# A change to a kernel

A Trainium2 kernel in Tile for eight cores. Each change is traced through the code before it is run; then its result is given, and at the end why.

## The inputs

From the reference program:

~~~python
kernel_name = 'mk_xattn_seq_d1_seqx_r4_edb9d5'
~~~

The reference program's inputs, by name, type and shape, before any split over the cores:

~~~text
x: bfloat16 [8, 256, 256]
ctx_1024: bfloat16 [8, 256, 256]
mask_BxSxS2_fk0: bfloat16 [8, 256, 256]
L0_xattn_Wq: bfloat16 [256, 256]
L0_xattn_bq: bfloat16 [256]
L0_xattn_Wk: bfloat16 [256, 256]
L0_xattn_bk: bfloat16 [256]
L0_xattn_Wv: bfloat16 [256, 256]
L0_xattn_bv: bfloat16 [256]
L0_xattn_Wo: bfloat16 [256, 256]
L0_xattn_bo: bfloat16 [256]
L0_xattn_Wg: bfloat16 [256, 256]
L0_xattn_bg: bfloat16 [256]
L0_xattn_W1: bfloat16 [1024, 256]
L0_xattn_b1: bfloat16 [1024]
L0_xattn_W2: bfloat16 [256, 1024]
L0_xattn_b2: bfloat16 [256]
L0_xattn_g1: bfloat16 [256]
L0_xattn_be1: bfloat16 [256]
L0_xattn_g2: bfloat16 [256]
L0_xattn_be2: bfloat16 [256]
~~~

## The kernel

This version passes the check below.

~~~python
from contextlib import ExitStack
import concourse.bass as bass
import concourse.tile as tile
from concourse import mybir
from concourse.masks import make_identity
from concourse.libnrt import CoreAddress, get_dma_mask_from_physical
from concourse.replica_groups import logical_to_physical_core_id
F32 = mybir.dt.float32
BF = mybir.dt.bfloat16
ACT = mybir.ActivationFunctionType
ALU = mybir.AluOpType
ENG = mybir.EngineType
PFX = "L0_xattn_"
GROUPS = [list(range(8))]
LOW, MIN_RC, MAX_RC = 1.0e-34, 1.0e-34, 1.0e33
SHIFT = -74.0
def mask_to_rank0(rank):
    return get_dma_mask_from_physical(logical_to_physical_core_id(rank, 0), logical_to_physical_core_id(0, 0))
def input_shard_spec():
    b = (("core_a", "core_b", "hbm"), None, None)
    return {"x": b, "ctx_1024": b, "mask_BxSxS2_fk0": b}
def kernel(tc, ins, outs):
    nc = tc.nc
    out = outs[0]
    W = {k: ins[PFX + k] for k in ("Wq", "bq", "Wk", "bk", "Wv", "bv", "Wo", "bo", "Wg", "bg", "W1", "b1", "W2", "b2", "g1", "be1", "g2", "be2")}
    with ExitStack() as st:
        cp = st.enter_context(tc.sbuf_pool(name="const", bufs=1))
        wk = st.enter_context(tc.sbuf_pool(name="work", bufs=2))
        pp = st.enter_context(tc.sbuf_pool(name="pexp", bufs=4))
        ps = st.enter_context(tc.psum_pool(name="ps", bufs=1))
        res = cp.tile([128, 2, 256], BF, name="res")
        with tc.manual_schedule(engines={ENG.Pool, ENG.PE, ENG.Activation, ENG.DVE}):
            last, good, redo = compute(nc, tc, ins, W, cp, wk, pp, ps, res)
        tc.hold_ready_signals(GROUPS, behind=last.ins)
        res2 = cp.tile([128, 2, 256], BF, name="res2")
        ok = nc.values_load(good[0:1, 0:1], min_val=0, max_val=1)
        with tc.If(ok < 1):
            redo(res2)
        fine = nc.values_load(good[0:1, 0:1], engines=(ENG.Pool, ENG.SP), min_val=0, max_val=1)
        with tc.If(fine < 1):
            nc.sync.dma_start(out=res[:], in_=res2[:])
        every = [cp.tile([128, 8, 256], BF, name=f"every{s}") for s in range(2)]
        n_inc = sum(bin(mask_to_rank0(r)).count("1") for r in range(1, 8))
        with tc.collective(replica_groups=GROUPS, shared_outs=[e[:] for e in every], sems=2) as cc:
            for s in range(2):
                for arm in tc.SwitchCoreId([ENG.Pool, ENG.SP], n=512):
                    rank = arm.logical % 8
                    if rank == 0:
                        if s == 0:
                            cc.wait_entry_barrier(synchronizes=[e[:] for e in every])
                        nc.sync.dma_start(out=out[0, s * 128:(s + 1) * 128, :], in_=res[:, s, :])
                        cc.wait_inc(cc.sems[s], n_inc, acquire=[every[s][:]])
                        nc.sync.dma_start(out=out[1:8, s * 128:(s + 1) * 128, :].rearrange("b p d -> p b d"), in_=every[s][:, 1:8, :])
                    else:
                        base = arm.logical - rank
                        tp = logical_to_physical_core_id(base, arm.node_id_4)
                        tgt = CoreAddress.from_physical(tp)
                        cc.remote_dma(every[s][:, rank, :], res[:, s, :], remote_sem=cc.sems[s], pid=tgt.pnc, routing_id=tgt.rid,
                                      dma_engine_mask=get_dma_mask_from_physical(arm.pa.phys, tp))
def compute(nc, tc, ins, W, cp, wk, pp, ps, res):
    V, A, P, T = nc.vector, nc.scalar, nc.gpsimd, nc.tensor
    mm = T.matmul
    x_sb = cp.tile([128, 2, 256], BF, name="x_sb")
    nc.sync.dma_start(out=x_sb[:, 0, :], in_=ins["x"][0, :128, :])
    A.dma_start(out=x_sb[:, 1, :], in_=ins["x"][0, 128:, :])
    m_sb = cp.tile([128, 2, 256], BF, name="m_sb")
    nc.sync.dma_start(out=m_sb[:], in_=ins["mask_BxSxS2_fk0"][0].rearrange("(s p) t -> p s t", p=128))
    A.preload_act_table_set("natural_log_exp_and_others")
    WT = {}
    for n, src, kk, oo in (("Wq", W["Wq"][:, :], 2, 256), ("Wk", W["Wk"][:, :], 2, 256), ("Wv", W["Wv"][:, :], 2, 256), ("Wo", W["Wo"][:, :], 2, 256),
                           ("ctx", ins["ctx_1024"][0], 2, 256), ("Wg", W["Wg"][:, :], 2, 256), ("W1", W["W1"][:, :], 2, 1024), ("W2", W["W2"][:, :], 8, 256)):
        WT[n] = cp.tile([128, kk, oo], BF, name=n + "T")
        nc.sync.dma_start_transpose(out=WT[n][:], in_=src)
    count = [0]
    def bank(i, shape, dt, name):
        count[0] += 1
        return ps.tile(shape, dt, name=f"{name}_{count[0]}", offset=2048 * i)
    z = cp.tile([128, 128], BF, name="z")
    V.memset(z[:], 0.0)
    def keep_busy(n, b=0, w=4):
        wps = bank(b, [128, w, 128], F32, "wps")
        for _ in range(n):
            mm(wps[:], lhsT=z[:], rhs=z[:, None, :].to_broadcast([128, w, 128]), start=True, stop=True)
    keep_busy(6)
    keep_busy(1, 0, 2)
    ident = cp.tile([128, 128], BF, name="ident")
    iot = cp.tile([128, 8], mybir.dt.int32, name="iot")
    P.iota(iot[:], pattern=[[-16, 8]], base=0, channel_multiplier=1)
    make_identity(nc, ident[:])
    par = [cp.tile([6 - 2 * g, 128], BF, name=f"par{g}") for g in range(2)]
    bt = cp.tile([128, 1792], BF, name="bt")
    V.memset(bt[:], 0.0)
    BO = {"bv": 0, "bo": 256, "b2": 512, "b1": 768}
    rows = {"g1": (0, 0), "be1": (0, 2), "bq": (0, 4), "g2": (1, 0), "be2": (1, 2)}
    def load_par(n):
        g, r = rows[n]
        P.dma_start(out=par[g][r:r + 2, :], in_=W[n][:].rearrange("(k p) -> k p", p=128))
    def load_bias(n):
        P.dma_start(out=bt[0:1, BO[n]:BO[n] + W[n].shape[0]], in_=W[n][:].rearrange("(o d) -> o d", o=1))
    va = cp.tile([128, 2, 16, 17], BF, name="va")
    for n in ("g1", "be1", "bq"):
        load_par(n)
    load_bias("bv")
    load_bias("bo")
    P.dma_start(out=bt[1:2, 256:512], in_=W["bg"][:].rearrange("(o d) -> o d", o=1))
    load_par("g2")
    load_par("be2")
    load_bias("b1")
    load_bias("b2")
    P.memset(va[:, :, :, 16:17], 1.0)
    low = cp.tile([128, 16, 17], BF, name="low")
    P.memset(low[:], 0.0)
    P.memset(low[0:1, :, 16:17], LOW)
    big = cp.tile([128, 128], BF, name="big")
    mneg = cp.tile([128, 2, 256], BF, name="mneg")
    P.tensor_scalar(big[:], ident[:], 4.0e9, None, op0=ALU.mult)
    P.tensor_scalar(mneg[:], m_sb[:], -1.0, None, op0=ALU.add)
    pm = cp.tile([128, 8], F32, name="pm")
    ge = cp.tile([128, 8], F32, name="ge")
    V.tensor_scalar(ge[:], iot[:], 0, None, op0=ALU.is_ge)
    V.tensor_scalar(pm[:], iot[:], 15, None, op0=ALU.is_le)
    V.tensor_tensor(pm[:], pm[:], ge[:], op=ALU.mult)
    c_neg1e9 = cp.tile([128, 1], F32, name="c_neg1e9")
    V.memset(c_neg1e9[:], -1.0e9)
    c_eps = cp.tile([128, 1], F32, name="c_eps")
    V.memset(c_eps[:], 1e-5)
    ones = cp.tile([128, 128], BF, name="ones")
    V.memset(ones[:], 1.0)
    pmx = [cp.tile([128, 4, 128], BF, name=f"pmx{i}") for i in range(2)]
    A.activation(pmx[1][:], pm[:, 4:8, None].to_broadcast([128, 4, 128]), ACT.Identity)
    V.tensor_copy(pmx[0][:], pm[:, 0:4, None].to_broadcast([128, 4, 128]))
    sel2 = cp.tile([128, 128], BF, name="sel2")
    def bias(ps, n):
        mm(ps, lhsT=sel2[:], rhs=bt[:, BO[n]:BO[n] + 256], start=True, stop=False)
    def biasT(ps, n, o, first):
        mm(ps, lhsT=bt[:, BO[n] + o:BO[n] + o + 128], rhs=sel2[:, :ps.shape[-1]], start=first, stop=False)
    mv = cp.tile([128, 2, 2], F32, name="mv1")
    st1 = cp.tile([128, 2, 6], F32, name="st1")
    rstd1 = cp.tile([128, 2, 1], F32, name="rstd1")
    def ln1_stats(s):
        V.bn_stats(st1[:, s, :], x_sb[:, s, :])
    def ln1_aggr(s):
        V.bn_aggr(mv[:, s, :], st1[:, s, :])
        A.activation(rstd1[:, s, :], mv[:, s, 1:2], ACT.Ln, bias=c_eps[:], scale=1.0)
        A.activation(rstd1[:, s, :], rstd1[:, s, :], ACT.Exp, scale=-0.5)
    ln1_stats(0)
    V.tensor_scalar(sel2[:], iot[:, 0:1].to_broadcast([128, 128]), 1, None, op0=ALU.is_le)
    ln1_aggr(0)
    ln1_stats(1)
    ln1_aggr(1)
    wT = cp.tile([128, 2, 256], BF, name="wT")
    mT_ps = bank(4, [128, 2, 256], BF, "mT_ps")
    for q in range(2):
        for t in range(2):
            T.transpose(mT_ps[:, t, q * 128:(q + 1) * 128], m_sb[:, q, t * 128:(t + 1) * 128], ident[:])
    w0 = cp.tile([128, 2], BF, name="w0")
    prm = [cp.tile([128, 6 - 2 * g], F32, name=f"prm{g}") for g in range(2)]
    pps = [None, None]
    def tr_prm(g):
        n = par[g].shape[0]
        pps[g] = bank(5 - g, [128, n], BF, "pps")
        T.transpose(pps[g][:], par[g][:], ident[:n, :n])
    def make_prm(g):
        V.tensor_copy(prm[g][:], pps[g][:])
    def col(n, i):
        g, r = rows[n]
        return prm[g][:, r + i:r + i + 1]
    keep_busy(1, 0, 2)
    xh = cp.tile([128, 2, 256], BF, name="xh")
    psT = [[bank(6 - 4 * s + k, [128, 128], BF, "psT") for k in range(2)] for s in range(2)]
    xnT = cp.tile([128, 2, 256], BF, name="xnT")
    qT = cp.tile([128, 2, 256], BF, name="qT")
    kT = cp.tile([128, 2, 256], BF, name="kT")
    qm = cp.tile([128, 2, 16, 128], BF, name="qm")
    def ln1(s):
        V.tensor_scalar(xh[:, s, :], x_sb[:, s, :], mv[:, s, 0:1], rstd1[:, s, :], op0=ALU.subtract, op1=ALU.mult)
        for k in range(2):
            T.transpose(psT[s][k][:], xh[:, s, k * 128:(k + 1) * 128], ident[:])
    def ln1_evac(s):
        A.activation(xnT[:, 0, s * 128:(s + 1) * 128], psT[s][0][:], ACT.Identity, bias=col("be1", 0), scale=col("g1", 0))
        V.tensor_scalar(xnT[:, 1, s * 128:(s + 1) * 128], psT[s][1][:], col("g1", 1), col("be1", 1), op0=ALU.mult, op1=ALU.add)
    def proj(o, n, m, ss=slice(0, 256)):
        for k in range(2):
            mm(o, lhsT=WT[n][:, k, m * 128:(m + 1) * 128], rhs=xnT[:, k, ss], start=(k == 0), stop=(k == 1))
    ln1(0)
    V.tensor_scalar(w0[:], mT_ps[:, :, 0], 1.0, 1.0e-6, op0=ALU.is_ge, op1=ALU.max)
    A.activation(wT[:], mT_ps[:], ACT.Exp, bias=c_neg1e9[:], scale=1.0e9)
    zs = bank(0, [128, 1], F32, "zs")
    xs = bank(1, [128, 2], F32, "xs")
    rz = cp.tile([128, 1], F32, name="rz")
    g1z = cp.tile([128, 2], F32, name="g1z")
    xm = cp.tile([128, 2], BF, name="xm")
    for t in range(2):
        mm(zs[:], lhsT=ones[:], rhs=w0[:, t:t + 1], start=(t == 0), stop=(t == 1))
    tr_prm(0)
    ln1(1)
    make_prm(0)
    for k in range(2):
        for t in range(2):
            mm(xs[:, k:k + 1], lhsT=xh[:, t, k * 128:(k + 1) * 128], rhs=w0[:, t:t + 1], start=(t == 0), stop=(t == 1))
    V.reciprocal(rz[:], zs[:])
    ln1_evac(0)
    V.tensor_scalar(g1z[:], prm[0][:, 0:2], rz[:], -1.0, op0=ALU.mult, op1=ALU.mult)
    ln1_evac(1)
    V.tensor_tensor(g1z[:], xs[:], g1z[:], op=ALU.mult)
    V.tensor_tensor(xm[:], g1z[:], prm[0][:, 2:4], op=ALU.subtract)
    q00 = bank(0, [128, 128], F32, "q")
    q01 = bank(6, [128, 128], F32, "q")
    q1 = bank(7, [128, 256], F32, "q")
    k0 = bank(1, [128, 256], F32, "k")
    k1 = bank(4, [128, 256], F32, "k")
    km = bank(5, [128, 2], F32, "km")
    proj(q00[:], "Wq", 0, slice(0, 128))
    for h in range(0, 4, 2):
        V.scalar_tensor_tensor(qm[:, 0, h:h + 2, :], q00[:, None, :].to_broadcast([128, 2, 128]), col("bq", 0),
                               pm[:, h:h + 2, None].to_broadcast([128, 2, 128]), op0=ALU.add, op1=ALU.mult)
    proj(k0[:], "Wk", 0)
    for m2 in range(2):
        for k in range(2):
            mm(km[:, m2:m2 + 1], lhsT=WT["Wk"][:, k, m2 * 128:(m2 + 1) * 128], rhs=xm[:, k:k + 1], start=(k == 0), stop=(k == 1))
    proj(q01[:], "Wq", 0, slice(128, 256))
    proj(q1[:], "Wq", 1)
    proj(k1[:], "Wk", 1)
    vps = bank(5, [128, 2, 256], F32, "v_")
    def make_v(t):
        bias(vps[:, t, :], "bv")
        for k in range(2):
            mm(vps[:, t, :], lhsT=xnT[:, k, t * 128:(t + 1) * 128], rhs=WT["Wv"][:, k, :], start=False, stop=(k == 1))
    def make_qm(s, h, n, eng=V):
        return eng.tensor_tensor(qm[:, s, h:h + n, :], qT[:, h // 8, None, s * 128:(s + 1) * 128].to_broadcast([128, n, 128]), pmx[h % 8 // 4][:, :n, :], op=ALU.mult)
    nkm = cp.tile([128, 2], F32, name="nkm")
    A.activation(nkm[:], km[:], ACT.Identity)
    A.activation(kT[:, 0, :], k0[:], ACT.Identity, bias=nkm[:, 0:1], scale=1.0)
    A.activation(qT[:, 0, 0:128], q00[:], ACT.Identity, bias=col("bq", 0), scale=1.0)
    A.activation(qT[:, 0, 128:256], q01[:], ACT.Identity, bias=col("bq", 0), scale=1.0)
    V.tensor_scalar(qT[:, 1, :], q1[:], col("bq", 1), None, op0=ALU.add)
    scs, pvs, pw = {}, {}, {}
    ON_PE = (7,)
    def scores(c):
        s, c4 = c // 4, c % 4
        m = c4 // 2
        scs[c] = bank(2 * (c % 2), [128, 2, 512], F32, "sc")
        for t in range(2):
            o = scs[c][:, t, :].rearrange("p (h s) -> p h s", h=4)
            tt = slice(t * 128, (t + 1) * 128)
            if c == 0:
                continue
            mm(o, lhsT=kT[:, m, tt], rhs=qm[:, s, 4 * c4:4 * c4 + 4, :], start=True, stop=(c not in ON_PE))
            if c in ON_PE:
                mm(o, lhsT=mneg[:, s, tt], rhs=big[:, None, :].to_broadcast([128, 4, 128]), start=False, stop=True)
        if c == 0:
            for h in range(0, 4, 2):
                for t in range(2):
                    o = scs[c][:, t, :].rearrange("p (h s) -> p h s", h=4)
                    mm(o[:, h:h + 2, :], lhsT=kT[:, 0, t * 128:(t + 1) * 128], rhs=qm[:, 0, h:h + 2, :], start=True, stop=True)
    def expo(c):
        pw[c] = pp.tile([128, 2, 4, 128], BF, name="p")
        A.activation(pw[c][:].rearrange("p t h s -> p t (h s)"), scs[c][:], ACT.Exp, bias=SHIFT, scale=0.25)
    def mul(c):
        s = c // 4
        if c in ON_PE:
            return
        w = pp.tile([128, 2, 4, 128], BF, name="pw")
        V.tensor_tensor(w[:], pw[c][:], wT[:, :, None, s * 128:(s + 1) * 128].to_broadcast([128, 2, 4, 128]), op=ALU.mult)
        pw[c] = w
    def pv0(s):
        pvs[s] = bank(6 + s, [128, 16, 17], F32, "pv")
        mm(pvs[s][:], lhsT=sel2[:], rhs=low[:], start=True, stop=False)
    def pvm(c):
        s, c4 = c // 4, c % 4
        for j in range(4):
            h = 4 * c4 + j
            for t in range(2):
                mm(pvs[s][:, h, :], lhsT=pw[c][:, t, j, :], rhs=va[:, t, h, :], start=False, stop=(c4 == 3 and j == 3 and t == 1))
    X = [{}, {}]
    def pre(s, half):
        ss = slice(s * 128, (s + 1) * 128)
        if half == 0:
            X[s]["pr"] = bank(4 + s, [128, 256], F32, "pr")
            bias(X[s]["pr"][:], "bo")
            mm(X[s]["pr"][:], lhsT=ident[:], rhs=x_sb[:, s, :], start=False, stop=False)
        else:
            for k in range(2):
                mm(X[s]["pr"][:], lhsT=WT["ctx"][:, k, ss], rhs=WT["Wg"][:, k, :], start=False, stop=False)
    def norm(s):
        o = X[s]["o"] = wk.tile([128, 16, 16], BF, name="o")
        rc = wk.tile([128, 16, 1], F32, name="rc")
        V.reciprocal(rc[:], pvs[s][:, :, 16:17])
        X[s]["rc"] = rc
        V.tensor_tensor(o[:], pvs[s][:, :, 0:16], rc[:].to_broadcast([128, 16, 16]), op=ALU.mult)
    def oT(s):
        oT_ps = X[s]["oT_ps"] = bank(6, [128, 2, 128], BF, "oT_ps")
        of = X[s]["o"][:].rearrange("p h d -> p (h d)")
        for k in range(2):
            T.transpose(oT_ps[:, k, :], of[:, k * 128:(k + 1) * 128], ident[:])
    def oT_evac(s):
        t = X[s]["oT"] = wk.tile([128, 2, 128], BF, name="oT")
        V.tensor_copy(t[:], X[s]["oT_ps"][:])
    def wo(s):
        for k in range(2):
            mm(X[s]["pr"][:], lhsT=X[s]["oT"][:, k, :], rhs=WT["Wo"][:, k, :], start=False, stop=(k == 1))
    def stats(s):
        st6 = wk.tile([128, 6], F32, name="st6")
        V.bn_stats(st6[:], X[s]["pr"][:])
        X[s]["mv"] = wk.tile([128, 2], F32, name="mv2")
        V.bn_aggr(X[s]["mv"][:], st6[:])
    def rstd(s):
        r = X[s]["rstd"] = wk.tile([128, 1], F32, name="rstd")
        A.activation(r[:], X[s]["mv"][:, 1:2], ACT.Ln, bias=c_eps[:], scale=1.0)
        A.activation(r[:], r[:], ACT.Exp, scale=-0.5)
    def t2(s):
        t = X[s]["t2"] = wk.tile([128, 256], F32, name="t2")
        A.activation(t[:], X[s]["pr"][:], ACT.Identity)
    def t2h(s):
        t = X[s]["t2h"] = wk.tile([128, 256], BF, name="t2h")
        V.tensor_scalar(t[:], X[s]["pr"][:], X[s]["mv"][:, 0:1], X[s]["rstd"][:], op0=ALU.subtract, op1=ALU.mult)
    def lT(s):
        X[s]["lT_ps"] = [bank(2 + k, [128, 128], BF, "lT")[:] for k in range(2)]
        for k in range(2):
            T.transpose(X[s]["lT_ps"][k], X[s]["t2h"][:, k * 128:(k + 1) * 128], ident[:])
    def lT_evac(s):
        l = X[s]["lT"] = [wk.tile([128, 128], BF, name=f"lTs{k}") for k in range(2)]
        A.activation(l[0][:], X[s]["lT_ps"][0], ACT.Identity, bias=col("be2", 0), scale=col("g2", 0))
        V.tensor_scalar(l[1][:], X[s]["lT_ps"][1], col("g2", 1), col("be2", 1), op0=ALU.mult, op1=ALU.add)
    def ffn1_bias(s, which=(0, 1)):
        n = X[s]["n"] = 2 if s == 0 else 4
        per = 8 // n
        h = X[s].setdefault("hp", {})
        hT = X[s].setdefault("hT", {})
        for i in which:
            b = (0, 1)[i] if s == 0 else (4, 6, 0, 1)[i]
            h[i] = bank(b, [128, per, 128], F32, "hp")[:]
            hT[i] = wk.tile([128, per, 128], BF, name=f"hT{s}_{i}")
            for j in range(per):
                biasT(h[i][:, j, :], "b1", (i * per + j) * 128, j == 0)
    def ffn1(s, i):
        n = X[s]["n"]
        for j in range(8 // n):
            f = i * 8 // n + j
            for k in range(2):
                mm(X[s]["hp"][i][:, j, :], lhsT=WT["W1"][:, k, f * 128:(f + 1) * 128], rhs=X[s]["lT"][k][:], start=False, stop=(j == 8 // n - 1 and k == 1))
    def relu(s, i, on_act):
        if on_act:
            A.activation(X[s]["hT"][i][:], X[s]["hp"][i], ACT.Relu)
        else:
            V.tensor_scalar(X[s]["hT"][i][:], X[s]["hp"][i], 0.0, None, op0=ALU.max)
    def ffn2_bias(s):
        X[s]["yo"] = bank(7 - 5 * s, [128, 256], F32, "yo")
        bias(X[s]["yo"][:], "b2")
    def ffn2(s, i, last):
        n = X[s]["n"]
        for j in range(8 // n):
            f = i * 8 // n + j
            mm(X[s]["yo"][:], lhsT=X[s]["hT"][i][:, j, :], rhs=WT["W2"][:, f, :], start=False, stop=(j == 8 // n - 1 and last))
    def final(s, res=res):
        V.tensor_tensor(res[:, s, :], X[s]["yo"][:], X[s]["t2"][:], op=ALU.add)
    off = cp.tile([128, 2, 16], BF, name="off")
    good = cp.tile([1, 1], mybir.dt.int32, name="good")
    def check(s):
        r = X[s]["rc"][:].rearrange("p h o -> p (h o)")
        c = wk.tile([128, 16], F32, name="clamped")
        P.tensor_scalar(c[:], r, MIN_RC, MAX_RC, op0=ALU.max, op1=ALU.min)
        P.tensor_tensor(off[:, s, :], c[:], r, op=ALU.subtract)
    def verdict():
        n = bank(7, [1, 32], F32, "n")
        mm(n[:], lhsT=ones[:, 0:1], rhs=off[:].rearrange("p s h -> p (s h)"), start=True, stop=True)
        tot = wk.tile([1, 1], F32, name="tot")
        V.tensor_reduce(tot[:], n[:], axis=mybir.AxisListType.X, op=ALU.add)
        V.tensor_scalar(good[:], tot[:], 0.0, None, op0=ALU.is_equal)
    def redo(res2):
        bk = wk.tile([2, 128], BF, name="bk")
        nc.sync.dma_start(out=bk[:], in_=W["bk"][:].rearrange("(k p) -> k p", p=128))
        bps = bank(0, [128, 2], BF, "bps")
        T.transpose(bps[:], bk[:], ident[:2, :2])
        bkc = wk.tile([128, 2], F32, name="bkc")
        V.tensor_copy(bkc[:], bps[:])
        kf = wk.tile([128, 2, 256], BF, name="kf")
        for m in range(2):
            k_ = bank(1 + m, [128, 256], F32, "kf")
            for k in range(2):
                mm(k_[:], lhsT=WT["Wk"][:, k, m * 128:(m + 1) * 128], rhs=xnT[:, k, :], start=(k == 0), stop=(k == 1))
            V.tensor_scalar(kf[:, m, :], k_[:], bkc[:, m:m + 1], None, op0=ALU.add)
        for s in range(2):
            pvs[s] = bank(7, [128, 16, 17], F32, "pv")
            for c in range(4):
                sc = bank(2 * (c % 2), [128, 4, 256], F32, "scx")
                for j in range(4):
                    h = 4 * c + j
                    mm(sc[:, j, :], lhsT=qm[:, s, h, :], rhs=kf[:, h // 8, :], start=(j % 2 == 0), stop=False)
                for j in range(4):
                    mm(sc[:, j, :], lhsT=big[:], rhs=mneg[:, s, :], start=False, stop=(j % 2 == 1))
                nmax = wk.tile([128, 4], F32, name="nmax")
                V.tensor_reduce(nmax[:], sc[:], axis=mybir.AxisListType.X, op=ALU.max)
                V.tensor_scalar(nmax[:], nmax[:], -0.25, None, op0=ALU.mult)
                p = wk.tile([128, 4, 256], BF, name="pf")
                pT_ps = bank(4 + c % 2, [128, 2, 4, 128], BF, "pT")
                for j in range(4):
                    A.activation(p[:, j, :], sc[:, j, :], ACT.Exp, bias=nmax[:, j:j + 1], scale=0.25)
                    for t in range(2):
                        T.transpose(pT_ps[:, t, j, :], p[:, j, t * 128:(t + 1) * 128], ident[:])
                pw[0] = wk.tile([128, 2, 4, 128], BF, name="pTs")
                V.tensor_copy(pw[0][:], pT_ps[:])
                for j in range(4):
                    h = 4 * c + j
                    for t in range(2):
                        mm(pvs[s][:, h, :], lhsT=pw[0][:, t, j, :], rhs=va[:, t, h, :], start=(h == 0 and t == 0), stop=(h == 15 and t == 1))
            rest(s, res2)
    def rest(s, res2):
        X[s] = {}
        norm(s)
        pre(s, 0)
        pre(s, 1)
        oT(s)
        oT_evac(s)
        wo(s)
        stats(s)
        rstd(s)
        t2(s)
        t2h(s)
        lT(s)
        lT_evac(s)
        n = 2 if s == 0 else 4
        ffn1_bias(s, range(n))
        for i in range(n):
            ffn1(s, i)
            relu(s, i, True)
        ffn2_bias(s)
        for i in range(n):
            ffn2(s, i, i == n - 1)
        final(s, res2)
    scores(0)
    expo(0)
    make_qm(0, 4, 4)
    for h in range(0, 16, 4):
        last = make_qm(1, h, 4, P)
    V.tensor_scalar(kT[:, 1, :], k1[:], nkm[:, 1:2], None, op0=ALU.add)
    scores(1)
    expo(1)
    make_v(0)
    tr_prm(1)
    make_v(1)
    make_qm(0, 8, 4)
    make_qm(0, 12, 4)
    make_prm(1)
    V.tensor_copy(va[:, :, :, 0:16], vps[:].rearrange("p t (h d) -> p t h d", d=16))
    scores(2)
    expo(2)
    mul(0)
    pre(0, 0)
    pv0(0)
    scores(3)
    expo(3)
    pvm(0)
    pre(0, 1)
    mul(1)
    scores(4)
    expo(4)
    pvm(1)
    pre(1, 0)
    mul(2)
    scores(5)
    expo(5)
    pvm(2)
    mul(3)
    pvm(3)
    norm(0)
    check(0)
    scores(6)
    expo(6)
    pv0(1)
    mul(4)
    scores(7)
    expo(7)
    pvm(4)
    mul(5)
    oT(0)
    mul(6)
    oT_evac(0)
    pvm(5)
    pvm(6)
    wo(0)
    pvm(7)
    norm(1)
    check(1)
    stats(0)
    pre(1, 1)
    ffn1_bias(0)
    rstd(0)
    t2(0)
    t2h(0)
    oT(1)
    oT_evac(1)
    lT(0)
    wo(1)
    lT_evac(0)
    stats(1)
    verdict()
    ffn1_bias(1, (0, 1))
    ffn1(0, 0)
    ffn1(0, 1)
    rstd(1)
    t2h(1)
    relu(0, 0, True)
    relu(0, 1, True)
    ffn2_bias(0)
    ffn1_bias(1, (2,))
    lT(1)
    lT_evac(1)
    t2(1)
    ffn2(0, 0, False)
    ffn2(0, 1, True)
    ffn1_bias(1, (3,))
    final(0)
    for i in range(4):
        ffn1(1, i)
        relu(1, i, i % 2 == 1)
        if i == 0:
            ffn2_bias(1)
    for i in range(4):
        ffn2(1, i, i == 3)
    final(1)
    return last, good, redo
~~~

## The check

Each version is built for the chip and then run in the instruction-level simulator with its race detector on. The run must end, and the outputs must be finite and agree with the reference within bounds. A version can fail by a data race, a semaphore race, a deadlock, NaN or inf, wrong values, a read of memory that it has not written, or a refusal by the build. The simulator fills memory that was never written with NaN and refuses most reads of bytes that still belong to an earlier tile. Tile gives a tile its slot at its first write; tiles of one tag take their slots in the order in which the code first writes them, while other ready work may be reordered; a deadlock over slots is found when the kernel is built. The race detector takes semaphore waits and drains, with what follows from them, as order. Queue order serves between TensorE's matmuls and transposes, except in the row-tile case below; on another engine it does not order a compute instruction's write after an earlier compute instruction's read, whatever the distance. It also counts as data races, when nothing orders them, two engines on one PSUM bank and 32-partition quadrant, reads included; two matmuls from different row tiles of one tiling mode into one bank and quadrant; and two Pool instructions in which different Q7 cores both read or both write the same 16 partitions, the cores being counted from each operand's start partition. A wait on an engine's compute instruction covers its earlier compute instructions. Most reads of SBUF or PSUM bytes last written under another tensor's name are refused, padding included.

## Change 1, to the kernel above

~~~diff
--- before.py
+++ after.py
@@ -83,10 +83,6 @@
             mm(wps[:], lhsT=z[:], rhs=z[:, None, :].to_broadcast([128, w, 128]), start=True, stop=True)
     keep_busy(6)
     keep_busy(1, 0, 2)
-    ident = cp.tile([128, 128], BF, name="ident")
-    iot = cp.tile([128, 8], mybir.dt.int32, name="iot")
-    P.iota(iot[:], pattern=[[-16, 8]], base=0, channel_multiplier=1)
-    make_identity(nc, ident[:])
     par = [cp.tile([6 - 2 * g, 128], BF, name=f"par{g}") for g in range(2)]
     bt = cp.tile([128, 1792], BF, name="bt")
     V.memset(bt[:], 0.0)
@@ -97,24 +93,31 @@
         P.dma_start(out=par[g][r:r + 2, :], in_=W[n][:].rearrange("(k p) -> k p", p=128))
     def load_bias(n):
         P.dma_start(out=bt[0:1, BO[n]:BO[n] + W[n].shape[0]], in_=W[n][:].rearrange("(o d) -> o d", o=1))
-    va = cp.tile([128, 2, 16, 17], BF, name="va")
     for n in ("g1", "be1", "bq"):
         load_par(n)
-    load_bias("bv")
-    load_bias("bo")
-    P.dma_start(out=bt[1:2, 256:512], in_=W["bg"][:].rearrange("(o d) -> o d", o=1))
-    load_par("g2")
-    load_par("be2")
-    load_bias("b1")
-    load_bias("b2")
-    P.memset(va[:, :, :, 16:17], 1.0)
+    ident = cp.tile([128, 128], BF, name="ident")
+    iot = cp.tile([128, 8], mybir.dt.int32, name="iot")
+    P.iota(iot[:], pattern=[[-16, 8]], base=0, channel_multiplier=1)
+    make_identity(nc, ident[:])
+    va = cp.tile([128, 2, 16, 17], BF, name="va")
     low = cp.tile([128, 16, 17], BF, name="low")
-    P.memset(low[:], 0.0)
-    P.memset(low[0:1, :, 16:17], LOW)
     big = cp.tile([128, 128], BF, name="big")
-    mneg = cp.tile([128, 2, 256], BF, name="mneg")
-    P.tensor_scalar(big[:], ident[:], 4.0e9, None, op0=ALU.mult)
-    P.tensor_scalar(mneg[:], m_sb[:], -1.0, None, op0=ALU.add)
+    pmx = [cp.tile([128, 4, 128], BF, name=f"pmx{i}") for i in range(2)]
+    def pool_loads(names):
+        for n in names:
+            if n == "bg":
+                P.dma_start(out=bt[1:2, 256:512], in_=W["bg"][:].rearrange("(o d) -> o d", o=1))
+            elif n in rows:
+                load_par(n)
+            else:
+                load_bias(n)
+    def pool_constants():
+        P.memset(va[:, :, :, 16:17], 1.0)
+        P.memset(low[:], 0.0)
+        P.memset(low[0:1, :, 16:17], LOW)
+        P.tensor_copy(pmx[0][:], pm[:, 0:4, None].to_broadcast([128, 4, 128]))
+        P.tensor_scalar(big[:], ident[:], 4.0e9, None, op0=ALU.mult)
+    pool_loads(("bv",))
     pm = cp.tile([128, 8], F32, name="pm")
     ge = cp.tile([128, 8], F32, name="ge")
     V.tensor_scalar(ge[:], iot[:], 0, None, op0=ALU.is_ge)
@@ -124,11 +127,11 @@
     V.memset(c_neg1e9[:], -1.0e9)
     c_eps = cp.tile([128, 1], F32, name="c_eps")
     V.memset(c_eps[:], 1e-5)
+    c_mhalf = cp.tile([128, 1], F32, name="c_mhalf")
+    V.memset(c_mhalf[:], -0.5)
     ones = cp.tile([128, 128], BF, name="ones")
     V.memset(ones[:], 1.0)
-    pmx = [cp.tile([128, 4, 128], BF, name=f"pmx{i}") for i in range(2)]
     A.activation(pmx[1][:], pm[:, 4:8, None].to_broadcast([128, 4, 128]), ACT.Identity)
-    V.tensor_copy(pmx[0][:], pm[:, 0:4, None].to_broadcast([128, 4, 128]))
     sel2 = cp.tile([128, 128], BF, name="sel2")
     def bias(ps, n):
         mm(ps, lhsT=sel2[:], rhs=bt[:, BO[n]:BO[n] + 256], start=True, stop=False)
@@ -143,11 +146,14 @@
         V.bn_aggr(mv[:, s, :], st1[:, s, :])
         A.activation(rstd1[:, s, :], mv[:, s, 1:2], ACT.Ln, bias=c_eps[:], scale=1.0)
         A.activation(rstd1[:, s, :], rstd1[:, s, :], ACT.Exp, scale=-0.5)
+    mneg = cp.tile([128, 2, 256], BF, name="mneg")
     ln1_stats(0)
     V.tensor_scalar(sel2[:], iot[:, 0:1].to_broadcast([128, 128]), 1, None, op0=ALU.is_le)
     ln1_aggr(0)
     ln1_stats(1)
     ln1_aggr(1)
+    pool_loads(("bo", "bg", "g2", "be2", "b1", "b2"))
+    pool_constants()
     wT = cp.tile([128, 2, 256], BF, name="wT")
     mT_ps = bank(4, [128, 2, 256], BF, "mT_ps")
     for q in range(2):
@@ -165,6 +171,7 @@
     def col(n, i):
         g, r = rows[n]
         return prm[g][:, r + i:r + i + 1]
+    tr_prm(0)
     keep_busy(1, 0, 2)
     xh = cp.tile([128, 2, 256], BF, name="xh")
     psT = [[bank(6 - 4 * s + k, [128, 128], BF, "psT") for k in range(2)] for s in range(2)]
@@ -183,25 +190,25 @@
         for k in range(2):
             mm(o, lhsT=WT[n][:, k, m * 128:(m + 1) * 128], rhs=xnT[:, k, ss], start=(k == 0), stop=(k == 1))
     ln1(0)
-    V.tensor_scalar(w0[:], mT_ps[:, :, 0], 1.0, 1.0e-6, op0=ALU.is_ge, op1=ALU.max)
-    A.activation(wT[:], mT_ps[:], ACT.Exp, bias=c_neg1e9[:], scale=1.0e9)
+    A.activation(wT[:, :, 0:128], mT_ps[:, :, 0:128], ACT.Exp, bias=c_neg1e9[:], scale=1.0e9)
+    make_prm(0)
     zs = bank(0, [128, 1], F32, "zs")
     xs = bank(1, [128, 2], F32, "xs")
     rz = cp.tile([128, 1], F32, name="rz")
     g1z = cp.tile([128, 2], F32, name="g1z")
     xm = cp.tile([128, 2], BF, name="xm")
+    ln1(1)
+    V.tensor_scalar(w0[:], wT[:, :, 0], 1.0e-6, None, op0=ALU.max)
     for t in range(2):
         mm(zs[:], lhsT=ones[:], rhs=w0[:, t:t + 1], start=(t == 0), stop=(t == 1))
-    tr_prm(0)
-    ln1(1)
-    make_prm(0)
     for k in range(2):
         for t in range(2):
             mm(xs[:, k:k + 1], lhsT=xh[:, t, k * 128:(k + 1) * 128], rhs=w0[:, t:t + 1], start=(t == 0), stop=(t == 1))
+    ln1_evac(0)
     V.reciprocal(rz[:], zs[:])
-    ln1_evac(0)
+    ln1_evac(1)
+    A.activation(wT[:, :, 128:256], mT_ps[:, :, 128:256], ACT.Exp, bias=c_neg1e9[:], scale=1.0e9)
     V.tensor_scalar(g1z[:], prm[0][:, 0:2], rz[:], -1.0, op0=ALU.mult, op1=ALU.mult)
-    ln1_evac(1)
     V.tensor_tensor(g1z[:], xs[:], g1z[:], op=ALU.mult)
     V.tensor_tensor(xm[:], g1z[:], prm[0][:, 2:4], op=ALU.subtract)
     q00 = bank(0, [128, 128], F32, "q")
@@ -249,13 +256,14 @@
             if c in ON_PE:
                 mm(o, lhsT=mneg[:, s, tt], rhs=big[:, None, :].to_broadcast([128, 4, 128]), start=False, stop=True)
         if c == 0:
-            for h in range(0, 4, 2):
-                for t in range(2):
+            for t in range(2):
+                for h in range(0, 4, 2):
                     o = scs[c][:, t, :].rearrange("p (h s) -> p h s", h=4)
                     mm(o[:, h:h + 2, :], lhsT=kT[:, 0, t * 128:(t + 1) * 128], rhs=qm[:, 0, h:h + 2, :], start=True, stop=True)
     def expo(c):
         pw[c] = pp.tile([128, 2, 4, 128], BF, name="p")
-        A.activation(pw[c][:].rearrange("p t h s -> p t (h s)"), scs[c][:], ACT.Exp, bias=SHIFT, scale=0.25)
+        for ts in ((0, 2),) if c in range(1, 7) else ((0, 1), (1, 2)):
+            A.activation(pw[c][:, ts[0]:ts[1]].rearrange("p t h s -> p t (h s)"), scs[c][:, ts[0]:ts[1], :], ACT.Exp, bias=SHIFT, scale=0.25)
     def mul(c):
         s = c // 4
         if c in ON_PE:
@@ -306,14 +314,20 @@
         V.bn_aggr(X[s]["mv"][:], st6[:])
     def rstd(s):
         r = X[s]["rstd"] = wk.tile([128, 1], F32, name="rstd")
-        A.activation(r[:], X[s]["mv"][:, 1:2], ACT.Ln, bias=c_eps[:], scale=1.0)
-        A.activation(r[:], r[:], ACT.Exp, scale=-0.5)
+        if s == 0:
+            P.tensor_tensor(r[:], X[s]["mv"][:, 1:2], c_eps[:], op=ALU.add)
+            P.tensor_tensor(r[:], r[:], c_mhalf[:], op=ALU.pow)
+        else:
+            A.activation(r[:], X[s]["mv"][:, 1:2], ACT.Ln, bias=c_eps[:], scale=1.0)
+            A.activation(r[:], r[:], ACT.Exp, scale=-0.5)
     def t2(s):
         t = X[s]["t2"] = wk.tile([128, 256], F32, name="t2")
         A.activation(t[:], X[s]["pr"][:], ACT.Identity)
     def t2h(s):
         t = X[s]["t2h"] = wk.tile([128, 256], BF, name="t2h")
-        V.tensor_scalar(t[:], X[s]["pr"][:], X[s]["mv"][:, 0:1], X[s]["rstd"][:], op0=ALU.subtract, op1=ALU.mult)
+        for k in range(2):
+            kc = slice(k * 128, (k + 1) * 128)
+            V.tensor_scalar(t[:, kc], X[s]["pr"][:, kc], X[s]["mv"][:, 0:1], X[s]["rstd"][:], op0=ALU.subtract, op1=ALU.mult)
     def lT(s):
         X[s]["lT_ps"] = [bank(2 + k, [128, 128], BF, "lT")[:] for k in range(2)]
         for k in range(2):
@@ -450,13 +464,13 @@
     pv0(0)
     scores(3)
     expo(3)
+    pre(0, 1)
     pvm(0)
-    pre(0, 1)
     mul(1)
     scores(4)
     expo(4)
+    pre(1, 0)
     pvm(1)
-    pre(1, 0)
     mul(2)
     scores(5)
     expo(5)
@@ -471,45 +485,45 @@
     mul(4)
     scores(7)
     expo(7)
+    oT(0)
     pvm(4)
     mul(5)
-    oT(0)
+    oT_evac(0)
     mul(6)
-    oT_evac(0)
+    wo(0)
     pvm(5)
+    stats(0)
+    rstd(0)
     pvm(6)
-    wo(0)
     pvm(7)
+    t2h(0)
     norm(1)
     check(1)
-    stats(0)
+    t2(0)
     pre(1, 1)
     ffn1_bias(0)
-    rstd(0)
-    t2(0)
-    t2h(0)
+    lT(0)
+    keep_busy(1, 3)
     oT(1)
     oT_evac(1)
-    lT(0)
+    lT_evac(0)
     wo(1)
-    lT_evac(0)
     stats(1)
+    rstd(1)
     verdict()
-    ffn1_bias(1, (0, 1))
     ffn1(0, 0)
     ffn1(0, 1)
-    rstd(1)
-    t2h(1)
+    ffn1_bias(1, (0, 1))
     relu(0, 0, True)
     relu(0, 1, True)
+    t2h(1)
     ffn2_bias(0)
-    ffn1_bias(1, (2,))
+    ffn2(0, 0, False)
+    ffn2(0, 1, True)
     lT(1)
     lT_evac(1)
     t2(1)
-    ffn2(0, 0, False)
-    ffn2(0, 1, True)
-    ffn1_bias(1, (3,))
+    ffn1_bias(1, (2, 3))
     final(0)
     for i in range(4):
         ffn1(1, i)
~~~

### Trace

1. The hunks, in order.
- Setup: `ident`, `iot`, `P.iota` and `make_identity` move below the first three parameter loads.
- Pool setup: loads and memsets move into `pool_loads` and `pool_constants`. `pmx[0]` goes from DVE to Pool. The `P.tensor_scalar` calls on `big` and `mneg` leave their places.
- New `c_mhalf` [128,1] F32.
- `mneg` is declared just before `ln1_stats(0)`. Both pool helpers are called after `ln1_aggr(1)`.
- `tr_prm(0)` (bank 5) moves up.
- `wT` is made in two halves from bank 4, and `w0` is read from `wT`.
- `scores(0)` swaps its loops, and `expo` splits chunks 0 and 7.
- `rstd(0)` moves to Pool with `pow`, and `t2h` is split by columns.
- Main sequence: `pre`, `oT`, `wo`, `stats` and others are reordered, and `keep_busy(1, 3)` is added after `lT(0)`.

2. Identity and iota. `make_identity(nc, ident[:])` still precedes the first transpose, into `mT_ps`. `iot` is still written by Pool before `V.tensor_scalar(ge[:], iot[:], ...)`. The DVE queue waits for three more DMA issues; nothing among those loads waits for DVE. Closed.

3. Pool closures. `pool_constants` reads `pm`, which is bound and written by DVE before the call. `pmx[0]` is first read in `make_qm(0, 4, 4)`, after the call, under the same name. Row 1 of `bt` still gets `bg` after `V.memset(bt[:], 0.0)`. `va`, `low` and `big` are written before `pv0(0)`, `pvm(0)` and `scores(7)`. All operands are in SBUF, so Pool may touch them.

4. Who writes `mneg`? The old line `P.tensor_scalar(mneg[:], m_sb[:], -1.0, None, op0=ALU.add)` is deleted. `pool_constants` writes `va`, `low` twice, `pmx[0]` and `big`, and nothing else. The added line is only `mneg = cp.tile([128, 2, 256], BF, name="mneg")`. No other added line names it. Yet `scores(7)`, since `ON_PE = (7,)`, runs `mm(o, lhsT=mneg[:, s, tt], ...)`, and `redo` reads it too. So `mneg` has readers and no writer. This is a real fault; if the kernel reaches simulation, chunk 7 takes unwritten bytes.

5. Front banks. `tr_prm(0)` writes bank 5; `make_prm(0)` reads it before `km` takes bank 5. `psT[0]` has banks 6 and 7, `psT[1]` banks 2 and 3. `mT_ps` in bank 4 is last read by the second `wT` activation, and `k1` takes bank 4 afterwards. `w0` reads column 0 of `wT` for both t, inside the first half. The values are exp(1e9·(m−1)): 1 for a mask of 1 and 0 for a mask of 0, floored at 1e-6. That agrees with the old comparison. Does ACT writing `wT` columns 128 to 255 meet a concurrent reader? The reader of column 0 touches other columns, and Tile tracks the rest. `zs` and `xs` in banks 0 and 1 are read by DVE before `q00` and `k0` write there.

6. `expo` and `scores(0)`. For c=0 and 7, halves (0,1) and (1,2) read one bank each; for c=1..6 one pair (0,2) as before. The swapped loops write the same four 256-column pieces. In bank 0, h=0 then h=2 each have `start=True, stop=True`, with no accumulation across pieces. The has_written clearing, which the Trainium skill's PSUM page says clears bits but not data, does no harm here.

7. `rstd(0)`. Pool reads `X[0]["mv"]` and `c_eps`, all [128,1] F32 in SBUF, then applies `pow` with −0.5 in place. Each Q7 core handles its own partitions from start 0 in both instructions, so the read-back stays within one core. Whether `pow` is accepted on Pool is something the Trainium skill does not say. No fault is shown.

8. Middle order. `oT(0)` takes bank 6 after `norm(0)` read `pvs[0]`. `wo(0)` accumulates into bank 4 after both halves of `pre`, and `stats(0)` follows. `ffn1_bias(0)` takes banks 0 and 1 after `expo(6)`. `lT(0)` takes banks 2 and 3 after `expo(7)`, which is earlier on ACT. These orders close.

9. `lT(0); keep_busy(1, 3); oT(1); oT_evac(1); lT_evac(0)`. With n=1, b=3, w=4, `wps = bank(b, [128, w, 128], F32, "wps")` has offset 2048·3 = 6144 and 4·128·4 = 2048 bytes: all of bank 3. `lT(0)` has just filled `bank(2 + k, ...)`, so k=1 lies in bank 3. Is that tile finished with? Its reader is the DVE line `V.tensor_scalar(l[1][:], X[s]["lT_ps"][1], ...)` in `lT_evac(0)`, written later. Hence `wps` cannot have its bytes until that DVE read is done.

10. Can that read go first? The four compute engines are under `tc.manual_schedule`, so each keeps its written order. On DVE, `oT_evac(1)`, `V.tensor_copy(t[:], X[s]["oT_ps"][:])`, stands before the `lT_evac(0)` read. It needs the transposes of `oT(1)` on PE. On PE those stand behind the `keep_busy` matmul. The ring is: PE `wps` matmul → release of `lT` in bank 3 → DVE `lT_evac(0)` → DVE `oT_evac(1)` → PE `oT(1)` → the `wps` matmul. No member can start on any schedule. The earlier `keep_busy` calls use bank 0 before any live tile there, so they do not form such a ring.

11. The rest of the tail. `ffn1_bias(1, (0, 1))` takes banks 4 and 6 after `t2(0)` and `oT_evac(1)`. `ffn1_bias(1, (2, 3))` takes banks 0 and 1 after both `relu(0, ...)`. `ffn2_bias(0)` takes bank 7 after `verdict` read it. `lT(1)` takes banks 2 and 3 after `lT_evac(0)`. No further ring appears.

12. Two faults stand. The unwritten `mneg`, read at `scores(7)`, is one, and an objection at the build is possible. The ring over bank 3 is a slot deadlock, certain on every schedule and found at the build, before any simulation. The forecast is a deadlock, with the `mneg` read as the nearest alternative.

Verdict before the run: it deadlocks (chance of passing: 2 in 100).

### Result

The version deadlocked.

~~~text
concourse.bass_interp.DeadlockException: Deadlock detected!
Tile wps_37_488 (needed by I-489, InstMatmult from kernel.py::83) is waiting for a slot of tag 'offset=6144 bytes=2048 bufs=1 align_bytes=32' of pool 'ps' (bufs=1); all of that tag's slots are held by lT_36_485.
If the tiles on a line above must be live at the same time, raise bufs= for their tag or give some of them another tag.
If tiles on the same bytes must be live at the same time, give one of them other bytes, for example with offset= or a larger ring window.
Core 0, ins I-491, InstMatmult from kernel.py::303 deadlocked waiting for instruction I-489, InstMatmult from kernel.py::83 to start in instruction I-491
Core 0, ins I-492, InstMatmult from kernel.py::303 deadlocked waiting for instruction I-491, InstMatmult from kernel.py::303 to start in instruction I-492
Core 0, ins I-494, InstTensorCopy from kernel.py::306 deadlocked waiting for instruction I-492, InstMatmult from kernel.py::303 to complete in instruction I-494
Core 0, ins I-494, InstTensorCopy from kernel.py::306 deadlocked waiting for instruction I-491, InstMatmult from kernel.py::303 to complete in instruction I-494
Core 0, ins I-498, InstTensorScalarPtr from kernel.py::338 deadlocked waiting for instruction I-494, InstTensorCopy from kernel.py::306 to start in instruction I-498
Core 0, ins I-499, InstMatmult from kernel.py::309 deadlocked waiting for instruction I-494, InstTensorCopy from kernel.py::306 to complete in instruction I-499
Core 0, ins I-499, InstMatmult from kernel.py::309 deadlocked waiting for instruction I-492, InstMatmult from kernel.py::303 to start in instruction I-499
Core 0, ins I-500, InstMatmult from kernel.py::309 deadlocked waiting for instruction I-494, InstTensorCopy from kernel.py::306 to complete in instruction I-500
Core 0, ins I-500, InstMatmult from kernel.py::309 deadlocked waiting for instruction I-499, InstMatmult from kernel.py::309 to start in instruction I-500
[cut]
~~~

## Trying a fix

Steps 9 and 10 hold: `wps_37_488` needs offset 6144, held by `lT_36_485`, and I-489 blocks I-491. The filler can take a bank whose readers precede it; bank 4 qualifies after `t2(0)`. Step 4's missing `mneg` write also needs restoring, in `pool_constants`.

~~~diff
--- before.py
+++ after.py
@@ -118,4 +118,5 @@
         P.tensor_copy(pmx[0][:], pm[:, 0:4, None].to_broadcast([128, 4, 128]))
         P.tensor_scalar(big[:], ident[:], 4.0e9, None, op0=ALU.mult)
+        P.tensor_scalar(mneg[:], m_sb[:], -1.0, None, op0=ALU.add)
     pool_loads(("bv",))
     pm = cp.tile([128, 8], F32, name="pm")
@@ -504,5 +505,5 @@
     ffn1_bias(0)
     lT(0)
-    keep_busy(1, 3)
+    keep_busy(1, 4)
     oT(1)
     oT_evac(1)
~~~

Bank 4's `pr` is last read by `t2h(0)` and `t2(0)`, both queued before the filler and independent of it; `hp` takes the bank later, so no ring closes. `mneg` is written on Pool well before `scores(7)`, at no extra space. The remaining risk is the first execution of `pow` on Pool and of the reordered tail, which the deadlock hid. Chance of passing: 88 in 100.

The patched version passed the check.

The pass confirms that the ring is gone and that `mneg` has a writer; it did not test the two edits apart, and the patched version was not run on a chip. For the check the patch cures both faults. It keeps the filler, but ties it, and `oT(1)` behind it on PE, to the ScalarE read in `t2(0)`. Another place is `keep_busy(1, 3)` before `lT(0)`, where bank 3 waits for `expo(7)`.

## Why change 1 failed

The deciding rule comes from the code and the message: under `tc.manual_schedule` each listed engine keeps its written order, and one offset of pool `ps` has one slot (`bufs=1`), freed only after its tile's last use. Before the change no filler stood between `lT(0)` and its readers. The second fault has its own rule: every tile that is read needs a writer.

On a chip. The build stops while the instructions are being ordered, so no program exists and nothing reaches a chip.

The trace in hindsight. Steps 9 and 10 decided it. One detail of step 3 is false: `make_qm(0, 4, 4)` takes `pmx[h % 8 // 4]` with h = 4, which is `pmx[1]`. The first read of `pmx[0]` in code order is the Pool call `make_qm(1, h, 4, P)` with h = 0, which also comes after `pool_constants()`, so the forecast does not change. Step 4 holds: in the failing version `mneg` is read by `scores(7)` and by `redo`, and no line writes it. No run showed that fault, since the build stopped first; the patched version restores the write in `pool_constants`. Step 7 left open whether `pow` is accepted on Pool. The patch leaves `rstd` alone and the patched version passed, so the build and the simulator accept it.

To carry over. When a filler matmul is added under a fixed engine order, compute its bank and bytes, find the live tile there, and check whether any use of that tile still to come, or work queued ahead of that use, needs the filler or an instruction behind it on the filler's own engine. When a block of setup lines is moved, confirm that each tile still read keeps a writer.
